# Conditioned attention layer with decaying temporal mix and quantized feed-forward

A Trainium2 kernel in raw Bass, and a series of changes to it. Each change is traced through the code, then its result is given.

The kernel handles 32 chunks of 128 rows, four in each of eight batches. At build time twelve Python generators, the streams, append instructions to five engine queues; each `yield` lists keys that must be in `T` before the stream resumes, and the loop picks the stream with the lowest `cost`. The waits of an appended op name semaphore tokens of ops appended earlier; `act`, `dve` and `pool` also wait for their own previous op. Matmul results go through six PSUM banks handed out by `ring`, plus the fixed banks `TB` and `SB`. On-chip buffers are reused in turn: `G` and `MOD` have two slots by batch parity, `ZQ` four by chunk, `X1` three by batch.

## The inputs

The reference program's inputs, by name, type and shape:

~~~text
x: float32 [8, 512, 256]
itok_B_0_7: int32 [8]
condB_tauraws: float32 [8]
cond_256: float32 [8, 64]
condB_bn2: float32 [8]
cond_1024: float32 [8, 256]
L0_cond_weight: float32 [8, 256, 256]
L0_cond_bias: float32 [8, 256]
L0_attn_Wq: float32 [256, 256]
L0_attn_Wk: float32 [256, 256]
L0_attn_Wv: float32 [256, 256]
L0_attn_Wo: float32 [256, 256]
L0_attn_G1: float32 [256, 16]
L0_attn_G2: float32 [16, 256]
L0_attn_gamma: float32 [256]
L0_attn_beta: float32 [256]
L0_attn_theta: float32 [16, 1, 16]
L0_cond2_tau_ctx: float32 []
L0_cond2_Wg: float32 [256, 512]
L0_cond2_bg: float32 [256]
L0_cond2_Wn1: float32 [64, 256]
L0_cond2_bn1: float32 [64]
L0_cond2_Wsoma: float32 [256, 256]
L0_cond2_bsoma: float32 [256]
L0_cond2_Wtemp: float32 [256, 256]
L0_cond2_btemp: float32 [256]
L0_cond2_Wout: float32 [256, 256]
L0_cond2_gamma: float32 [256]
L0_cond2_beta: float32 [256]
L0_ffn_w_gate: float32 [1024, 256]
L0_ffn_w_up: float32 [1024, 256]
L0_ffn_w_down: float32 [256, 1024]
~~~

## The kernel

This version passes the check below.

~~~python
import concourse.bass as bass
from concourse import mybir
from contextlib import ExitStack
import numpy as np
NB, NT, CH = 8, 512, 256
NJ = 4
P = 128
MAGIC = 12582912.0
WP = {}
_off = 0
for _n, _w in (("g1", 256), ("g2", 256), ("wo", 512), ("wg", 1024), ("wn1", 256), ("wsoma", 512), ("wtemp", 512),
               ("wout", 512), ("wn2", 8), ("bg", 2), ("bsoma", 2), ("btemp", 2), ("bn1", 1), ("taurow", 1)):
    WP[_n] = (_off, _off + _w)
    _off += _w
WPN = _off
BP = {}
_off = 0
for _n, _w in (("theta", 256), ("tau", 9), ("ga", 256), ("ba", 256), ("gc", 256), ("bc", 256), ("blend", 2048)):
    BP[_n] = (_off, _off + _w)
    _off += _w
BPN = _off
CP = {}
_off = 0
for _n, _w in (("ident", 128), ("mask", 128), ("diff", 128), ("smask", 256), ("ncol", 4), ("tail", 1), ("pexp", 512)):
    CP[_n] = (_off, _off + _w)
    _off += _w
CPN = _off
class Tok:
    def __init__(self, sem, value, at=0.0):
        self.sem, self.value, self.at = sem, value, at
class Queue:
    def __init__(self, sem, strict, lag):
        self.sem, self.strict, self.lag = sem, strict, lag
        self.rate = 2.1 if lag == 0.2 else 1.0
        self.count, self.items, self.seen, self.clock = 0, [], {}, 0.0
    def wait(self, *toks):
        for t in toks:
            if t is None:
                continue
            self.clock = max(self.clock, t.at)
            if self.seen.get(t.sem, 0) < t.value:
                self.seen[t.sem] = t.value
                self.items.append(lambda e, t=t: e.wait_ge(t.sem, t.value))
    def op(self, waits, *fns):
        if self.strict and self.count:
            self.wait(Tok(self.sem, self.count))
        self.wait(*waits)
        for f, cost in fns:
            self.clock += cost * self.rate
        for f, cost in fns[:-1]:
            self.items.append(f)
        self.count += 1
        last = fns[-1][0]
        self.items.append(lambda e: last(e).then_inc(self.sem, 1))
        return Tok(self.sem, self.count, self.clock + self.lag)
    def dma(self, waits, sem, value, fn):
        self.wait(*waits)
        self.items.append(lambda e: fn(e).then_inc(sem, 16))
        return Tok(sem, value, self.clock + 3.0)
class Bank:
    def __init__(self, ap):
        self.ap, self.free = ap, []
class Ring:
    def __init__(self, banks):
        self.banks = banks
    def take(self):
        b = min((b for b in self.banks if b.free is not None), key=lambda b: max([t.at for t in b.free], default=0.0))
        w, b.free = b.free, None
        return b, w
def build(nc, x, xT, condW, ids, wpack, wqkv, bpack, cpack, ffnw, out):
    f32, bf16, i32 = mybir.dt.float32, mybir.dt.bfloat16, mybir.dt.int32
    ALU = mybir.AluOpType
    ACT = mybir.ActivationFunctionType
    AX = mybir.AxisListType.X
    ctx = ExitStack()
    with ctx:
        def sb(name, shape, dt=f32):
            return ctx.enter_context(nc.sbuf_tensor(name, shape, dt))
        def sem(name):
            return ctx.enter_context(nc.semaphore(name))
        W = sb("W", [P, WPN])
        B = sb("B", [P, BPN])
        C = sb("C", [P, CPN])
        PX = C[0:32, CP["pexp"][0]:CP["pexp"][1]].rearrange("p (j t) -> p j t", j=4)
        IDS = sb("IDS", [1, NB], i32)
        WQ = sb("WQ", [P, 2, 1024])
        CS = sb("CS", [P, NJ, 512])
        L = sb("L", [P, 8, P])
        UBL = sb("UBL", [32, CH])
        END = sb("END", [P, 8])
        LA = sb("LA", [P, 16])
        ALC = sb("ALC", [P, 1])
        ONES = sb("ONES", [P, P])
        EPS = sb("EPS", [P, 2])
        HB = sb("HB", [P, 6])
        FW = sb("FW", [P, 3, 2048], bf16)
        WS = sb("WS", [P, 8])
        X = sb("X", [P, NJ, CH])
        XT = sb("XT", [P, 2, NT])
        CW = sb("CW", [P, 514])
        YT = sb("YT", [P, 2, NT])
        TH = sb("TH", [P, 2, 512])
        TG = sb("TG", [P, 3, CH])
        V = sb("V", [P, 2, 512])
        SQK = TH
        QP = sb("QP", [P, 2, 512])
        KP = sb("KP", [P, 2, 512])
        QT = sb("QT", [P, 2, 512])
        KT = sb("KT", [P, 2, 512])
        EB = sb("EB", [P, 4, 4, P])
        SS = sb("SS", [P, 2, CH])
        OT = sb("OT", [P, 2, 2, P])
        OG = sb("OG", [P, 2, CH])
        ON = OG
        BN = sb("BN", [P, 2, 6])
        MV = sb("MV", [P, 2, 2])
        RS = sb("RS", [P, 2, 2])
        X1 = sb("X1", [P, 3, NJ, CH])
        X1T = sb("X1T", [P, 2, 2, NT])
        CT = sb("CT", [P, 2, NT])
        WGT = sb("WGT", [P, 2, NT])
        GT = WGT
        H1 = sb("H1", [65, NT])
        MT = sb("MT", [P, 32])
        MOD = sb("MOD", [P, 2, NJ, 8])
        AP_ = sb("AP_", [P, NJ, 32])
        G = sb("G", [P, 2, NJ, CH])
        UB = sb("UB", [32, 2, CH])
        GD = sb("GD", [P, 2, 4, CH])
        SC1 = GD[:, 0, :, :].rearrange("p a b -> p (a b)")
        TT = sb("TT", [P, 2, NT])
        SM = sb("SM", [P, 2, NT])
        TP = sb("TP", [P, 2, NT])
        SG = TP
        BN2 = sb("BN2", [P, 4, 6])
        MV2 = sb("MV2", [P, 4, 2])
        RS2 = sb("RS2", [P, 4, 2])
        ZN = sb("ZN", [P, 4, CH])
        ZG = ZN
        ZM = ZN
        AM = sb("AM", [P, 8, 4])
        ZQ = sb("ZQ", [P, 4, CH], bf16)
        FT = sb("FT", [P, 2, 4])
        FH = sb("FH", [P, 1024])
        FS = FH
        HP = sb("HP", [P, 2, 1024])
        STG = HP[:, :, :].rearrange("p a b -> p (a b)")
        HM = sb("HM", [P, 1024], bf16)
        IDB = sb("IDB", [P, P], bf16)
        HQ = sb("HQ", [P, 2, 1024], bf16)
        banks = [ctx.enter_context(nc.psum_tensor(f"ps{i}", [P, 512], f32)) for i in range(8)]
        ring = Ring([Bank(b) for b in banks[:6]])
        TB = Bank(banks[6])
        SB = Bank(banks[7])
        pe, act, dve, pool, sp = (Queue(sem("s_" + n), n in ("act", "dve", "pool"), lag) for n, lag in (("pe", 0.25), ("act", 0.25), ("dve", 0.15), ("pool", 0.2), ("sp", 0)))
        s_w, s_b, s_c, s_i, s_f, s_u, s_q, s_b2, s_g = (sem("d" + n) for n in "wbcifuqBg")
        s_x = [sem(f"dx{i}") for i in range(NJ)]
        s_xt, s_cw = sem("dxt"), sem("dcw")
        s_o = [sem(f"do{i}") for i in range(12)]
        T = {}
        def got(*k):
            return T.get(k)
        def w_(n):
            return W[:, WP[n][0]:WP[n][1]]
        def b_(n):
            return B[:, BP[n][0]:BP[n][1]]
        def c_(n):
            return C[:, CP[n][0]:CP[n][1]]
        def size(a):
            n = 1
            for v in a.shape[1:]:
                n *= v
            return n
        def mm(o, l, r, start=True, stop=True):
            return (lambda e: e.matmul(o, l, r, start=start, stop=stop, skip_group_check=True),
                    size(r) * 0.42e-3 if r.dtype == bf16 else max(size(r) * 0.84e-3, size(l) * 1.1e-3))
        def tr(o, i):
            return lambda e: e.transpose(o, i, c_("ident")), 0.11
        def trb(o, i):
            return lambda e: e.transpose(o, i, IDB[:, :]), 0.06
        def half(bk):
            return bk.ap[:, :].bitcast(bf16)
        def af(o, i, f, bias=0.0, scale=1.0):
            return lambda e: e.activation(o, i, f, bias=bias, scale=scale), 0.1 + size(o) * 0.84e-3
        def el(o, fn):
            return fn, 0.08 + size(o) * 1.05e-3
        def tt(o, a, b, op):
            return el(o, lambda e: e.tensor_tensor(o, a, b, op))
        def ts(o, a, s1, op0, s2=None, op1=None):
            if op1 is None:
                return el(o, lambda e: e.tensor_scalar(o, a, s1, None, op0))
            return el(o, lambda e: e.tensor_scalar(o, a, s1, s2, op0, op1))
        def stt(o, a, s, b, op0, op1):
            return el(o, lambda e: e.scalar_tensor_tensor(o, a, s, b, op0, op1))
        def cp(o, a):
            return el(o, lambda e: e.tensor_copy(o, a))
        def rec(o, a):
            return el(o, lambda e: e.reciprocal(o, a))
        def red_(o, a, op, absolute=False):
            return el(a, lambda e: e.tensor_reduce(o, a, AX, op, apply_absolute_value=absolute))
        def ms(o, v):
            return el(o, lambda e: e.memset(o, v))
        def bst(o, a):
            return el(a, lambda e: e.bn_stats(o, a))
        def bag(o, a):
            return el(o, lambda e: e.bn_aggr(o, a))
        ident, mask = c_("ident"), c_("mask")
        t_i = sp.dma([], s_i, 16, lambda e: e.dma_start(IDS[:, :], ids))
        t_c = act.dma([], s_c, 16, lambda e: e.dma_start(C[:, :], cpack))
        t_b = act.dma([], s_b, 16, lambda e: e.dma_start(B[:, 0:BP["blend"][0]], bpack[0:BP["blend"][0]].partition_broadcast(P)))
        def load(b):
            v = 16 * (b + 1)
            def cw(e):
                r = e.value_load(IDS[0:1, b:b + 1], min_val=0, max_val=NB - 1)
                return e.dma_start(CW[:, :], condW[bass.ds(r, 1), :, :].rearrange("a p n -> (a p) n"))
            T["cw", b] = sp.dma([t_i, got("y", b - 1)], s_cw, v, cw)
            T["xt", b] = sp.dma([got("y", b - 1)], s_xt, v, lambda e: e.dma_start(XT[:, :, :], xT[b]))
        def load_x(b, j):
            T["x", b, j] = sp.dma([got("x1", 4 * (b - 1) + j)], s_x[j], 16 * (b + 1),
                                  lambda e: e.dma_start(X[:, j, :], x[b, :, j, :]))
        load(0)
        t_g = sp.dma([], s_g, 16, lambda e: e.dma_start(W[:, 0:512], wpack[:, 0:512]))
        t_wq = sp.dma([], s_q, 16, lambda e: e.dma_start(WQ[:, :, 0:768], wqkv))
        t_w = sp.dma([], s_w, 16, lambda e: e.dma_start(W[:, 512:], wpack[:, 512:]))
        for j in range(NJ):
            load_x(0, j)
        t_b2 = sp.dma([], s_b2, 16, lambda e: e.dma_start(B[:, BP["blend"][0]:], bpack[BP["blend"][0]:].partition_broadcast(P)))
        t_idb = dve.op([t_c], cp(IDB[:, :], c_("ident")))
        t_one = dve.op([], ms(ONES[:, :], 1.0))
        t_ap0 = dve.op([], ms(AP_[:, :, :], 0.0))
        t_v0 = dve.op([], ms(V[:, :, :], 0.0))
        t_h1 = dve.op([], ms(H1[64:65, :], 1.0))
        dve.op([], ms(EPS[:, 0:1], 4e-5))
        t_eps = dve.op([], ms(EPS[:, 1:2], -0.5))
        bk, fr = ring.take()
        g1, g2 = w_("g1")[0:16, :], w_("g2")[0:16, :]
        t1 = pe.op([t_g] + fr, *[mm(bk.ap[:, k * 256:(k + 1) * 256], g1[:, k * P:(k + 1) * P], g2) for k in range(2)])
        t_wg = act.op([t1], af(WQ[:, :, 768:1024], bk.ap[:, :].rearrange("p (k n) -> p k n", k=2), ACT.Copy))
        bk.free = [t_wg]
        TWO_PI = 6.283185307179586
        c1, c2 = 6.28125, 0.0019350051879882812
        c3 = TWO_PI - c1 - c2
        def rotation(j0, j1):
            n = (j1 - j0) * 256
            ang, red, rnd = STG[:, 0:n], STG[:, 1024:1024 + n], SC1[:, 0:n]
            t = None
            for j in range(j0, j1):
                t = dve.op([t_b, t_c, T.get(("cs", 0))], ts(ang[:, (j - j0) * 256:(j - j0 + 1) * 256], b_("theta"), c_("ncol")[:, j:j + 1], ALU.mult))
            t_s = T.get(("cs", 0))
            for cs, off in ((0, 0.25), (1, 0.0)):
                t = dve.op([t, t_s], ts(rnd, ang, 1.0 / TWO_PI, ALU.mult, off, ALU.add))
                t = dve.op([t], ts(rnd, rnd, MAGIC, ALU.add, MAGIC, ALU.subtract))
                t = dve.op([t], stt(red, rnd, -c1, ang, ALU.mult, ALU.add))
                t = dve.op([t], stt(red, rnd, -c2, red, ALU.mult, ALU.add))
                t = dve.op([t], stt(red, rnd, -c3, red, ALU.mult, ALU.add))
                t = dve.op([t], ts(red, red, off * TWO_PI, ALU.add, 3.1415925, ALU.min))
                t = dve.op([t], ts(red, red, -3.1415925, ALU.max))
                dst = CS[:, j0:j1, :].rearrange("p j (h c d) -> p j h c d", h=16, c=2)[:, :, :, cs, :]
                t_s = act.op([t], af(dst, red.rearrange("p (j h d) -> p j h d", j=j1 - j0, h=16), ACT.Sin))
            t = dve.op([t_s], ts(CS[:, j0:j1, :], CS[:, j0:j1, :], 0.5, ALU.mult))
            for j in range(j0, j1):
                T["cs", j] = t
        rotation(0, 1)
        t_half = dve.op([t_w], ts(HB[:, :], W[:, WP["bg"][0]:WP["bg"][0] + 6], 0.5, ALU.mult))
        bl = b_("blend").rearrange("p (d c) -> p d c", d=8)
        blc = b_("blend").rearrange("p (d c) -> p c d", d=8)
        def stream_tables():
            yield [("sqk", 0)]
            rotation(1, 4)
            yield [("rq", 0)]
            t0 = dve.op([], ms(LA[:, :], 0.0))
            t0 = dve.op([t_b], cp(LA[:, 0:9], b_("tau")))
            t0 = dve.op([t_w, t0], cp(LA[:, 9:10], w_("taurow")))
            p1, p2 = SC1[:, 0:16], SC1[:, 16:32]
            t1 = dve.op([t0, T["cs", 3]], stt(p1, LA[:, :], -1.0, LA[:, :], ALU.mult, ALU.max))
            t1 = act.op([t1], af(p2, p1, ACT.Exp, scale=-1.0))
            t1 = act.op([t1], af(p1, p2, ACT.Ln, bias=1.0))
            t1 = dve.op([t1], stt(LA[:, :], LA[:, :], 0.0, p1, ALU.max, ALU.add))
            t_la = dve.op([t1], ts(LA[:, :], LA[:, :], -1.0, ALU.mult))
            mx = STG[:, 0:256]
            t2 = dve.op([t_b2, T["cs", 3]], red_(mx, blc, ALU.max))
            t2 = dve.op([t2], tt(bl, bl, mx.unsqueeze(1).to_broadcast([P, 8, CH]), ALU.subtract))
            T["alc"] = act.op([t_la], af(ALC[:, :], LA[:, 8:9], ACT.Exp))
            for d in range(8):
                t1 = act.op([t_la, t_c], af(L[:, d, :], c_("diff"), ACT.Exp, scale=LA[:, d:d + 1]))
            T["end"] = act.op([t_la], af(END[:, :], LA[:, 0:8], ACT.Exp, scale=c_("tail")))
            T["px"] = act.op([t_la], af(PX[:, :, :], c_("pexp")[0:32, :].rearrange("p (j t) -> p j t", j=4), ACT.Exp,
                                        scale=LA[0:32, 9:10]))
            t2 = act.op([t2], af(bl, bl, ACT.Exp))
            T["L"] = dve.op([t1], tt(L[:, :, :], L[:, :, :], mask.unsqueeze(1).to_broadcast([P, 8, P]), ALU.mult))
            yield [("em", 1)]
            t2 = dve.op([t2], red_(mx, blc, ALU.add))
            t2 = dve.op([t2], rec(mx, mx))
            yield [("em", 2)]
            T["bl"] = dve.op([t2], tt(bl, bl, mx.unsqueeze(1).to_broadcast([P, 8, CH]), ALU.mult))
            T["ubl"] = None
            for j in range(NJ):
                T["ubl"] = act.dma([T["bl"]], s_u, 64,
                                   lambda e, j=j: e.dma_start(UBL[8 * j:8 * j + 8, :], B[0:1, BP["blend"][0]:BP["blend"][1]]
                                                              .rearrange("p (d c) -> p d c", d=8)))
        def ffn_weights():
            s = STG
            for n in range(3):
                yield ["bl"] if n == 0 else [("fw", n - 1)]
                td = sp.dma([T["bl"] if n == 0 else T["fw", n - 1]], s_f, 16 * (n + 1), lambda e, n=n: e.dma_start(s[:, :], ffnw[n]))
                T["wld", n] = td
                yield [("wld", n)]
                T["wsum", n] = dve.op([td], red_(WS[:, n:n + 1], s[:, :], ALU.add, True))
                yield [("wsum", n)]
                bk, fr = ring.take()
                t = pe.op([T["wsum", n], t_one] + fr, mm(bk.ap[:, 0:1], ONES[:, :], WS[:, n:n + 1]))
                T["ws", n] = t = dve.op([t], ts(WS[:, n:n + 1], bk.ap[:, 0:1], 1.0 / 262144, ALU.mult, 1e-5, ALU.max))
                bk.free = [t]
                t = dve.op([t], rec(WS[:, 3 + n:4 + n], WS[:, n:n + 1]))
                T["wq1", n] = t = dve.op([t], ts(s[:, :], s[:, :], WS[:, 3 + n:4 + n], ALU.mult, MAGIC, ALU.add))
                yield [("wq1", n)]
                T["wq2", n] = t = dve.op([t], ts(s[:, :], s[:, :], MAGIC + 1, ALU.min, MAGIC - 1, ALU.max))
                yield [("wq2", n)]
                T["fw", n] = dve.op([t], ts(FW[:, n, :], s[:, :], MAGIC, ALU.subtract))
            yield [("fw", 2)]
            t = dve.op([T["ws", 0], T["ws", 1]], stt(WS[:, 6:7], WS[:, 0:1], 0.5, WS[:, 1:2], ALU.mult, ALU.mult))
            T["ws", 3] = dve.op([T["ws", 0]], ts(WS[:, 7:8], WS[:, 0:1], 0.5, ALU.mult))
            T["ws", 4] = t
        NC = NB * NJ
        def N(*keys):
            return [k for k in keys if all(not isinstance(v, int) or v >= 0 for v in k[1:2])]
        def G_(*keys):
            return [T[k] for k in N(*keys)]
        def vheads(s):
            v = V[:, s, :]
            return bass.AP(v.tensor, v.offset, [list(v.ap[0]), [64, 8], [48, 2], [1, 16]])
        def vgroup(s, g):
            v = V[:, s, 128 * g:128 * g + 1]
            return bass.AP(v.tensor, v.offset, [list(v.ap[0]), [64, 2], [48, 2], [1, 16]])
        def stream_a():
            for b in range(NB):
                for o in range(2):
                    yield [("cw", b), ("xt", b)] + N(("proj", 4 * b - 1))
                    bk, fr = ring.take()
                    t = pe.op([T["cw", b], T["xt", b]] + fr,
                              *[mm(bk.ap[:, :], CW[:, h * 256 + o * P:h * 256 + (o + 1) * P], XT[:, h, :], h == 0, h == 1)
                                for h in range(2)])
                    ty = act.op([t] + G_(("proj", 4 * b - 1)), af(YT[:, o, :], bk.ap[:, :], ACT.Identity, bias=CW[:, 512 + o:513 + o]))
                    bk.free = [ty]
                T["y", b] = ty
                if b + 1 < NB:
                    load(b + 1)
                for j in range(NJ):
                    c = 4 * b + j
                    s, s3 = c % 2, c % 3
                    cols = slice(j * P, (j + 1) * P)
                    yield [("y", b)] + N(("rk", c - 2), ("rq", c - 2), ("og", c - 3), ("o", c - 2))
                    b1, f1 = ring.take()
                    b2, f2 = ring.take()
                    tp = pe.op([ty, t_wq, t_wg] + f1 + f2,
                               *[mm(bk.ap[:, :], YT[:, h, cols], WQ[:, h, n * 512:(n + 1) * 512], h == 0, h == 1)
                                 for n, bk in ((0, b1), (1, b2)) for h in range(2)])
                    T["proj", c] = tp
                    t1 = act.op([tp] + G_(("rk", c - 2), ("rq", c - 2)), af(TH[:, s, :], b1.ap[:, :], ACT.Tanh, scale=0.5))
                    T["tg", c] = act.op(G_(("og", c - 3)), af(TG[:, s3, :], b2.ap[:, 256:512], ACT.Tanh, scale=0.5))
                    T["v", c] = act.op([t_v0] + G_(("o", c - 2)), af(vheads(s), b2.ap[:, 0:256].rearrange("p (a w e) -> p a w e", a=8, w=2), ACT.Copy))
                    b2.free = [T["v", c]]
                    T["sqk", c] = tq = dve.op([t1], stt(SQK[:, s, :], TH[:, s, :], 1.0, b1.ap[:, :], ALU.add, ALU.mult))
                    b1.free = [tq]
                    yield [("sqk", c), ("cs", j)] + N(("qT", c - 2), ("smm", c - 2), ("kT", c - 2))
                    def rope(eng, dst, col, waits):
                        v = SQK[:, s, col:col + 256].rearrange("p (h d) -> p h d", h=16)
                        return eng.op(waits, tt(dst[:, s, :].rearrange("p (h c d) -> p h c d", h=16, c=2),
                                                v.unsqueeze(2).to_broadcast([P, 16, 2, 16]),
                                                CS[:, j, :].rearrange("p (h c d) -> p h c d", h=16, c=2), ALU.mult))
                    T["rk", c] = rope(pool, KP, 256, [tq, T["cs", j]] + G_(("kT", c - 2), ("smm", c - 2)))
                    T["rq", c] = rope(dve, QP, 0, [tq, T["cs", j]] + G_(("qT", c - 2)))
                    for nm, src, dst, rr in (("q", QP, QT, "rq"), ("k", KP, KT, "rk")):
                        yield [(rr, c)] + N(("e", c - 2), ("o", c - 2))
                        bk, fr = ring.take()
                        t = pe.op([T[rr, c], t_c] + fr, *[tr(bk.ap[:, g * P:(g + 1) * P], src[:, s, g * P:(g + 1) * P]) for g in range(4)])
                        T[nm + "T", c] = act.op([t] + G_(("e", c - 2), ("o", c - 2)), af(dst[:, s, :], bk.ap[:, :], ACT.Copy))
                        bk.free = [T[nm + "T", c]]
        def stream_b():
            for c in range(NC):
                j, s, s3 = c % 4, c % 2, c % 3
                yield [("qT", c), ("kT", c), ("v", c)] + N(("o", c - 1))
                eb = [ring.take() for _ in range(4)]
                te = pe.op([T["qT", c], T["kT", c]] + [w for _, fr in eb for w in fr],
                           *[mm(eb[i][0].ap[:, g * P:(g + 1) * P], KT[32 * i:32 * i + 32, s, g * P:(g + 1) * P],
                                QT[32 * i:32 * i + 32, s, g * P:(g + 1) * P]) for g in range(4) for i in range(4)])
                T["e", c] = te
                if j < NJ - 1:
                    t = pe.op([T["rk", c], T["v", c]] + G_(("ss", c - 1)),
                              *[mm(SB.ap[:, g * 64:(g + 1) * 64], KP[:, s, g * P:(g + 1) * P], vgroup(s, g),
                                   j == 0 and g == 0, g == 3) for g in range(4)])
                    T["smm", c] = t
                for i in range(4):
                    tm = dve.op([te] + G_(("o", c - 1)),
                                tt(EB[:, i, :, :], eb[i][0].ap[:, :].rearrange("p (g n) -> p g n", g=4),
                                   mask.unsqueeze(1).to_broadcast([P, 4, P]), ALU.mult))
                    eb[i][0].free = [tm]
                if j < NJ - 1:
                    T["ss", c] = dve.op([t] + G_(("o", c - 1)), tt(SS[:, s, :], SB.ap[:, 0:256], c_("smask"), ALU.mult))
                else:
                    T["ss", c] = T["ss", c - 1]
                T["em", c] = tm
                yield [("em", c)] + N(("wo", c - 2))
                bk, fr = ring.take()
                fns = []
                if j > 0:
                    fns += [mm(bk.ap[64 * (g % 2):64 * (g % 2) + 64, (g // 2) * P:(g // 2 + 1) * P],
                               SS[:, 1 - s, g * 64:(g + 1) * 64], QT[:, s, g * P:(g + 1) * P], g < 2, False) for g in range(4)]
                for w in range(2):
                    for p in range(8):
                        h = 2 * p + w
                        fns.append(mm(bk.ap[32 * (p % 4):32 * (p % 4) + 32, (p // 4) * P:(p // 4 + 1) * P],
                                      V[:, s, 64 * p + 32 * w:64 * p + 32 * w + 32], EB[:, h % 4, h // 4, :],
                                      j == 0 and w == 0 and p < 4, w == 1))
                to = pe.op([tm, T["v", c], T["qT", c]] + (G_(("ss", c - 1)) if j else []) + fr, *fns)
                T["o", c] = to
                if j == NJ - 1:
                    T["smm", c] = to
                T["ot", c] = act.op([to] + G_(("wo", c - 2)), af(OT[:, s, :, :], bk.ap[:, 0:256].rearrange("p (k n) -> p k n", k=2), ACT.Copy))
                bk.free = [T["ot", c]]
        def stream_c():
            wo = w_("wo").rearrange("p (k n) -> p k n", k=2)
            for c in range(NC):
                b, j, s = c // 4, c % 4, c % 2
                cols = slice(j * P, (j + 1) * P)
                yield [("o", c), ("x", b, j)]
                T["xb", c] = pool.op([T["x", b, j], t_b], tt(X[:, j, :], X[:, j, :], b_("ba"), ALU.add))
                yield [("ot", c), ("tg", c)] + N(("x1", c - 2))
                bk, fr = ring.take()
                T["wo", c] = t = pe.op([T["ot", c], t_w] + fr, *[mm(bk.ap[:, 0:256], OT[:, s, h, :], wo[:, h, :], h == 0, h == 1) for h in range(2)])
                T["og", c] = t = dve.op([t, T["tg", c]] + G_(("x1", c - 2)), stt(OG[:, s, :], TG[:, c % 3, :], 1.0, bk.ap[:, 0:256], ALU.add, ALU.mult))
                bk.free = [t]
                t = dve.op([t], bst(BN[:, s, :], OG[:, s, :]))
                t = dve.op([t] + G_(("on", c - 2)), bag(MV[:, s, :], BN[:, s, :]))
                t = pool.op([t, t_eps] + G_(("on", c - 2)), ts(RS[:, s, 0:1], MV[:, s, 1:2], EPS[:, 0:1], ALU.add))
                T["rs", c] = pool.op([t], tt(RS[:, s, 1:2], RS[:, s, 0:1], EPS[:, 1:2], ALU.pow))
                yield [("rs", c)] + N(("st", c - 12))
                T["on", c] = t = dve.op([T["rs", c]], ts(ON[:, s, :], OG[:, s, :], MV[:, s, 0:1], ALU.subtract, RS[:, s, 1:2], ALU.mult))
                t = pool.op([t, t_b], tt(ON[:, s, :], ON[:, s, :], b_("ga"), ALU.mult))
                T["x1", c] = t = pool.op([t, T["xb", c]] + G_(("st", c - 12)), tt(X1[:, b % 3, j, :], ON[:, s, :], X[:, j, :], ALU.add))
                if b + 1 < NB:
                    load_x(b + 1, j)
                yield [("x1", c)] + N(("gt", b - 2, 1), ("soma", b - 2, 1))
                bk, fr = ring.take()
                t = pe.op([t] + fr, *[tr(bk.ap[:, g * P:(g + 1) * P], X1[:, b % 3, j, g * P:(g + 1) * P]) for g in range(2)])
                T["x1t", c] = act.op([t] + G_(("gt", b - 2, 1), ("soma", b - 2, 1)),
                                     af(X1T[:, b % 2, :, cols], bk.ap[:, 0:256].rearrange("p (k n) -> p k n", k=2), ACT.Copy))
                bk.free = [T["x1t", c]]
        def stream_d():
            wn1 = w_("wn1").rearrange("p (k n) -> p k n", k=2)
            wg = w_("wg").rearrange("p (k n) -> p k n", k=4)
            wsoma = w_("wsoma").rearrange("p (k n) -> p k n", k=2)
            for b in range(NB):
                k = b % 2
                yield [("x1t", 4 * b + 3), "alc", "end"] + N(("wg", b - 1, 1), ("mod", b - 1))
                tx = T["x1t", 4 * b + 3]
                bk, fr = ring.take()
                t = pe.op([tx, t_w] + fr, *[mm(bk.ap[:, :], wn1[:, h, :], X1T[:, k, h, :], h == 0, h == 1) for h in range(2)])
                T["h1", b] = act.op([t, t_h1] + G_(("mod", b - 1)), af(H1[0:64, :], bk.ap[0:64, :], ACT.Gelu, bias=w_("bn1")[0:64, :]))
                bk.free = [T["h1", b]]
                for h in range(2):
                    T["ctx", b] = dve.op([tx, T["alc"]] + G_(("wg", b - 1, 1)), el(CT[:, h, :], lambda e, h=h, k=k: e.tensor_tensor_scan(
                        CT[:, h, :], ALC[:, 0:1].to_broadcast([P, NT]), X1T[:, k, h, :], 0.0, ALU.mult, ALU.add)))
                yield [("h1", b)] + N(("modv", b - 1), ("gd", 4 * (b - 2) + 3), ("u", b - 1))
                bk, fr = ring.take()
                T["mod", b] = t = pe.op([T["h1", b]] + fr, *[mm(bk.ap[:, j * 8:(j + 1) * 8], H1[0:65, j * P:(j + 1) * P], w_("wn2")[0:65, :]) for j in range(4)])
                t = act.op([t] + G_(("modv", b - 1)), af(MT[:, :], bk.ap[:, 0:32], ACT.Tanh, scale=0.5))
                bk.free = [t]
                T["modv", b] = tmod = dve.op([t] + G_(("gd", 4 * (b - 2) + 3), ("apd", b - 1)),
                                             ts(MOD[:, k, :, :], MT[:, :].rearrange("p (j d) -> p j d", j=4), 0.25, ALU.mult, 0.5, ALU.add))
                for j in range(NJ):
                    T["apd", b] = dve.op([tmod, T["end"], t_ap0] + G_(("u", b - 1)), tt(AP_[:, j, 8 * j:8 * j + 8], MOD[:, k, j, :], END[:, :], ALU.mult))
                for o in range(2):
                    yield [("ctx", b)] + N(("gtr", 4 * (b - 1) + 3))
                    bk, fr = ring.take()
                    T["wg", b, o] = t = pe.op([tx, T["ctx", b]] + fr,
                                              *[mm(bk.ap[:, :], wg[:, h, o * P:(o + 1) * P],
                                                   X1T[:, k, h, :] if h < 2 else CT[:, h - 2, :], h == 0, h == 3) for h in range(4)])
                    t = act.op([t, t_half] + G_(("gtr", 4 * (b - 1) + 3)), af(WGT[:, o, :], bk.ap[:, :], ACT.Tanh, bias=HB[:, o:o + 1], scale=0.5))
                    bk.free = [t]
                    T["gt", b, o] = dve.op([t], stt(GT[:, o, :], WGT[:, o, :], 1.0, X1T[:, k, o, :], ALU.add, ALU.mult))
                for o in range(2):
                    yield N(("sg", b - 1, 1))
                    bk, fr = ring.take()
                    T["soma", b, o] = t = pe.op([tx] + fr, *[mm(bk.ap[:, :], wsoma[:, h, o * P:(o + 1) * P], X1T[:, k, h, :], h == 0, h == 1) for h in range(2)])
                    T["sm", b, o] = act.op([t] + G_(("sg", b - 1, 1)), af(SM[:, o, :], bk.ap[:, :], ACT.Gelu, bias=w_("bsoma")[:, o:o + 1]))
                    bk.free = [T["sm", b, o]]
                for j in range(NJ):
                    yield [("gt", b, 1)] + N(("gd", 4 * (b - 2) + j), ("u", b - 2))
                    bk, fr = ring.take()
                    T["gtr", 4 * b + j] = t = pe.op([T["gt", b, 1]] + fr, *[tr(bk.ap[:, o * P:(o + 1) * P], GT[:, o, j * P:(j + 1) * P]) for o in range(2)])
                    T["g", 4 * b + j] = act.op([t] + G_(("gd", 4 * (b - 2) + j), ("u", b - 2)), af(G[:, k, j, :], bk.ap[:, 0:256], ACT.Copy))
                    bk.free = [T["g", 4 * b + j]]
                yield [("g", 4 * b + 3), ("apd", b), "ubl"] + N(("tmp", 4 * (b - 2) + 3))
                bk, fr = ring.take()
                T["u", b] = t = pe.op([T["apd", b]] + [T["g", 4 * b + j] for j in range(4)] + fr,
                                      *[mm(bk.ap[0:32, 0:256], AP_[:, j, :], G[:, k, j, :], j == 0, j == 3) for j in range(4)])
                T["ub", b] = dve.op([t, T["ubl"]] + G_(("tmp", 4 * (b - 2) + 3)), tt(UB[:, k, :], bk.ap[0:32, 0:256], UBL[:, :], ALU.mult))
                bk.free = [T["ub", b]]
        def stream_e():
            for c in range(NC):
                b, j = c // 4, c % 4
                k = b % 2
                bk = TB
                for q in range(2):
                    if q == 0:
                        yield [("g", c), ("modv", b), "bl"] + N(("tmpq", c - 1, q))
                    else:
                        yield N(("tmpq", c - 1, q), ("temp", b - 1, 1))
                    for d in range(4):
                        t = dve.op([T["g", c], T["modv", b], T["bl"]] + G_(("tmpq", c - 1, q)),
                                   stt(GD[:, q, d, :], bl[:, 4 * q + d, :], MOD[:, k, j, 4 * q + d:4 * q + d + 1], G[:, k, j, :], ALU.mult, ALU.mult))
                    T["gdq", c, q] = t
                    if q == 1:
                        T["gd", c] = t
                    yield [("gdq", c, q)] + ([("ub", b)] if q else [])
                    fns = []
                    for o in range(2):
                        oc = slice(o * P, (o + 1) * P)
                        for d in range(4):
                            fns.append(mm(bk.ap[:, oc], GD[:, q, d, oc], L[:, 4 * q + d, :], q == 0 and o == 0 and d == 0, False))
                        if j and q:
                            fns.append(mm(bk.ap[:, oc], UB[0:8 * j, k, oc], PX[0:8 * j, j, :], False, False))
                    T["tmpq", c, q] = pe.op([T["gdq", c, q], T["L"], T["px"]] + ([T["ub", b]] if q else bk.free), *fns)
                T["tmp", c] = T["tmpq", c, 1]
                T["tt", c] = act.op([T["tmp", c]] + G_(("temp", b - 1, 1)),
                                    af(TT[:, :, j * P:(j + 1) * P], bk.ap[:, 0:256].rearrange("p (k n) -> p k n", k=2), ACT.Copy))
                bk.free = [T["tt", c]]
        def stream_f():
            wtemp = w_("wtemp").rearrange("p (k n) -> p k n", k=2)
            wout = w_("wout").rearrange("p (k n) -> p k n", k=2)
            for b in range(NB):
                for o in range(2):
                    yield [("tt", 4 * b + 3), ("sm", b, o)] + N(("wout", 4 * (b - 1) + 3))
                    bk, fr = ring.take()
                    T["temp", b, o] = t = pe.op([T["tt", 4 * b + 3]] + fr, *[mm(bk.ap[:, :], wtemp[:, h, o * P:(o + 1) * P], TT[:, h, :], h == 0, h == 1) for h in range(2)])
                    t = act.op([t, t_half] + G_(("wout", 4 * (b - 1) + 3)), af(TP[:, o, :], bk.ap[:, :], ACT.Tanh, bias=HB[:, 4 + o:5 + o], scale=0.5))
                    bk.free = [t]
                    T["sg", b, o] = dve.op([t, T["sm", b, o]], stt(SG[:, o, :], TP[:, o, :], 1.0, SM[:, o, :], ALU.add, ALU.mult))
                for j in range(NJ):
                    c = 4 * b + j
                    s = c % 4
                    yield [("sg", b, 1)] + N(("ztr", c - 4))
                    bk, fr = ring.take()
                    T["wout", c] = t = pe.op([T["sg", b, 1]] + fr, *[mm(bk.ap[:, 0:256], SG[:, h, j * P:(j + 1) * P], wout[:, h, :], h == 0, h == 1) for h in range(2)])
                    T["zc", c] = act.op([t] + G_(("ztr", c - 4)), af(ZN[:, s, :], bk.ap[:, 0:256], ACT.Copy))
                    bk.free = [T["zc", c]]
                    t = dve.op([T["zc", c]], bst(BN2[:, s, :], ZN[:, s, :]))
                    t = dve.op([t] + G_(("zn", c - 4)), bag(MV2[:, s, :], BN2[:, s, :]))
                    t = pool.op([t, t_eps] + G_(("zn", c - 4)), ts(RS2[:, s, 0:1], MV2[:, s, 1:2], EPS[:, 0:1], ALU.add))
                    T["rs2", c] = pool.op([t], tt(RS2[:, s, 1:2], RS2[:, s, 0:1], EPS[:, 1:2], ALU.pow))
        def stream_g():
            for c in range(NC):
                s, a = c % 4, c % 8
                yield [("rs2", c), ("zc", c)] + N(("fin", c - 8))
                T["zn", c] = t = dve.op([T["zc", c], T["rs2", c]], ts(ZN[:, s, :], ZN[:, s, :], MV2[:, s, 0:1], ALU.subtract, RS2[:, s, 1:2], ALU.mult))
                t = dve.op([t], tt(ZG[:, s, :], ZN[:, s, :], b_("gc"), ALU.mult))
                t = dve.op([t], tt(ZG[:, s, :], ZG[:, s, :], b_("bc"), ALU.add))
                t = dve.op([t] + G_(("fin", c - 8)), red_(AM[:, a, 0:1], ZG[:, s, :], ALU.max, True))
                t = dve.op([t], ts(AM[:, a, 1:2], AM[:, a, 0:1], 1e-5, ALU.max, 1.0 / 127, ALU.mult))
                t = dve.op([t], rec(AM[:, a, 2:3], AM[:, a, 1:2]))
                T["zm", c] = t = dve.op([t], ts(ZM[:, s, :], ZG[:, s, :], AM[:, a, 2:3], ALU.mult, MAGIC, ALU.add))
        def stream_g2():
            for c in range(NC):
                s = c % 4
                yield [("zm", c)] + N(("gu", c - 4))
                bk, fr = ring.take()
                T["ztr", c] = t = pe.op([T["zm", c]] + fr, *[tr(bk.ap[:, g * P:(g + 1) * P], ZM[:, s, g * P:(g + 1) * P]) for g in range(2)])
                T["zq", c] = act.op([t] + G_(("gu", c - 4)), af(ZQ[:, c % 4, :], bk.ap[:, 0:256], ACT.Copy, bias=-MAGIC))
                bk.free = [T["zq", c]]
        def stream_h():
            wgt = FW[:, 0, :].rearrange("p (k n) -> p k n", k=2)
            wup = FW[:, 1, :].rearrange("p (k n) -> p k n", k=2)
            for c in range(NC):
                s, a = c % 2, c % 8
                for n in range(2):
                    nc_ = slice(n * 512, (n + 1) * 512)
                    yield [("zq", c), ("ws", 3), ("fw", 2)] + N(("fin", c - 2), ("hm", c - 2), ("hp", c - 1, n))
                    if n == 0:
                        tf0 = dve.op([T["zm", c], T["ws", 3]] + G_(("fin", c - 2)), tt(FT[:, s, 0:1], AM[:, a, 1:2], WS[:, 7:8], ALU.mult))
                        tf = dve.op([], stt(AM[:, a, 3:4], AM[:, a, 1:2], AM[:, a, 1:2], WS[:, 6:7], ALU.mult, ALU.mult))
                    b1, f1 = ring.take()
                    b2, f2 = ring.take()
                    t = pe.op([T["zq", c], T["fw", 0], T["fw", 1]] + f1 + f2,
                              *[mm(bk.ap[:, :], ZQ[:, c % 4, h * P:(h + 1) * P], w[:, h, nc_], h == 0, h == 1)
                                for bk, w in ((b1, wgt), (b2, wup)) for h in range(2)])
                    if n == 1:
                        T["gu", c] = t
                    t = act.op([t, tf0] + G_(("hp", c - 1, n)), af(FH[:, nc_], b1.ap[:, :], ACT.Tanh, scale=FT[:, s, 0:1]))
                    t = dve.op([t], stt(FS[:, nc_], FH[:, nc_], 1.0, b1.ap[:, :], ALU.add, ALU.mult))
                    b1.free = [t]
                    T["hp", c, n] = t = dve.op([t, T["fw", 2]] + G_(("hm", c - 2)), tt(HP[:, s, nc_], FS[:, nc_], b2.ap[:, :], ALU.mult))
                    b2.free = [t]
                yield [("hp", c, 1)] + N(("htr", c - 1))
                t = dve.op([t], red_(FT[:, s, 1:2], HP[:, s, :], ALU.max, True))
                t = dve.op([t, tf], ts(FT[:, s, 1:2], FT[:, s, 1:2], AM[:, a, 3:4], ALU.mult, 1e-5, ALU.max))
                t = dve.op([t], rec(FT[:, s, 2:3], FT[:, s, 1:2]))
                t = dve.op([t], ts(FT[:, s, 2:3], FT[:, s, 2:3], AM[:, a, 3:4], ALU.mult, 127.0, ALU.mult))
                T["fq", c] = dve.op([T["ws", 2], t], ts(FT[:, s, 3:4], FT[:, s, 1:2], WS[:, 2:3], ALU.mult, 1.0 / 127, ALU.mult))
                t = pool.op([t], ts(HP[:, s, :], HP[:, s, :], FT[:, s, 2:3], ALU.mult, MAGIC, ALU.add))
                T["hm", c] = pool.op([t] + G_(("htr", c - 1)), ts(HM[:, :], HP[:, s, :], -MAGIC, ALU.add, 1.0, ALU.mult))
        def stream_i():
            wdn = FW[:, 2, :].rearrange("p (k n) -> p k n", k=8)
            for c in range(NC):
                b, j, s = c // 4, c % 4, c % 2
                yield [("hm", c)] + N(("dn", c - 2))
                for n in range(2):
                    bk, fr = ring.take()
                    T["htr", c] = t2 = pe.op([T["hm", c]] + fr, *[trb(half(bk)[:, g * P:(g + 1) * P], HM[:, n * 512 + g * P:n * 512 + (g + 1) * P]) for g in range(4)])
                    T["hq", c] = th = act.op([t2] + G_(("dn", c - 2)), af(HQ[:, s, n * 512:(n + 1) * 512], half(bk)[:, 0:512], ACT.Copy))
                    bk.free = [th]
                yield [("hq", c)]
                bk, fr = ring.take()
                T["dn", c] = t = pe.op([T["hq", c], T["fw", 2]] + fr, *[mm(bk.ap[:, 0:256], HQ[:, s, i * P:(i + 1) * P], wdn[:, i, :], i == 0, i == 7) for i in range(8)])
                T["fin", c] = t = dve.op([t, T["fq", c]] + [T["x1t", c]], stt(X1[:, b % 3, j, :], bk.ap[:, 0:256], FT[:, s, 3:4], X1[:, b % 3, j, :], ALU.mult, ALU.add))
                bk.free = [t]
                T["st", c] = sp.dma([t], s_o[c % 12], 16 * (c // 12 + 1), lambda e, b=b, j=j: e.dma_start(out[b, j], X1[:, b % 3, j, :]))
        def stream_w():
            yield from ffn_weights()
        streams = [[g(), None] for g in (stream_i, stream_h, stream_g2, stream_g, stream_f, stream_e, stream_d, stream_c, stream_b, stream_a, stream_w, stream_tables)]
        for g in streams:
            g[1] = next(g[0])
        while streams:
            best = None
            for n, g in enumerate(streams):
                if g[1] is not None and any(k not in T for k in g[1]):
                    continue
                ready = max([T[k].at for k in g[1] or []], default=0.0)
                start = max(ready + 2.0, pe.clock)
                cost = (start, n)
                if best is None or cost < best[0]:
                    best = (cost, g)
            assert best is not None, [g[1] for g in streams]
            g = best[1]
            try:
                g[1] = next(g[0])
            except StopIteration:
                streams.remove(g)
        sp.wait(*[T["st", c] for c in range(20, 32)])
        act.wait(Tok(s_u, 64))
        block = ctx.enter_context(nc.Block())
        @block.sync
        def _(e):
            for f in sp.items:
                f(e)
        @block.gpsimd
        def _(e):
            for f in pool.items:
                f(e)
        @block.vector
        def _(e):
            for f in dve.items:
                f(e)
        @block.scalar
        def _(e):
            for f in act.items:
                f(e)
        @block.tensor
        def _(e):
            for f in pe.items:
                f(e)
def _cols(a, k):
    a = np.asarray(a)
    return np.ascontiguousarray(a.reshape(k, P, -1).transpose(1, 0, 2).reshape(P, -1))
def _pad(a):
    a = np.asarray(a)
    o = np.zeros((P, a.shape[1]), a.dtype)
    o[:a.shape[0]] = a
    return o
def _wide(a):
    o = np.zeros((a.shape[0], P), a.dtype)
    o[:, :a.shape[1]] = a
    return o
def _constants():
    p, f = np.arange(P)[:, None], np.arange(P)[None, :]
    pe = np.zeros((P, NJ, P), np.float32)
    for r in range(32):
        for J in range(NJ):
            pe[r, J] = np.maximum(128 * (J - r // 8 - 1) + np.arange(P) + 1, 0)
    parts = {
        "ident": np.eye(P), "mask": (f >= p) * 1.0, "diff": np.maximum(f - p, 0),
        "smask": (p // 32 == (np.arange(256)[None, :] % 64) // 16) * 1.0,
        "ncol": p + 128 * np.arange(4)[None, :], "tail": 127 - p, "pexp": pe.reshape(P, 512),
    }
    return np.concatenate([np.asarray(parts[n], np.float32) for n in CP], axis=1)
def kernel(**inputs):
    import concourse.bacc as _bacc
    from concourse import mybir as _mybir
    from concourse.bass_utils import run_bass_kernel_spmd as _run
    a = {n: np.asarray(v) for n, v in inputs.items()}
    x = a["x"]
    cwt = a["L0_cond_weight"].transpose(0, 2, 1).reshape(8, 2, P, 256).transpose(0, 2, 1, 3).reshape(8, P, 512)
    cwb = a["L0_cond_bias"].reshape(8, 2, P).transpose(0, 2, 1)
    wp = {
        "wo": _cols(a["L0_attn_Wo"], 2), "wg": _cols(a["L0_cond2_Wg"].T, 4), "wn1": _cols(_wide(a["L0_cond2_Wn1"].T), 2),
        "wsoma": _cols(a["L0_cond2_Wsoma"].T, 2), "wtemp": _cols(a["L0_cond2_Wtemp"].T, 2),
        "wout": _cols(a["L0_cond2_Wout"].T, 2), "g1": _pad(a["L0_attn_G1"].T), "g2": _pad(a["L0_attn_G2"]),
        "wn2": _pad(np.concatenate([a["cond_256"].T, a["condB_bn2"][None, :]], axis=0)),
        "bg": _cols(a["L0_cond2_bg"][:, None], 2), "bsoma": _cols(a["L0_cond2_bsoma"][:, None], 2),
        "btemp": _cols(a["L0_cond2_btemp"][:, None], 2), "bn1": _pad(a["L0_cond2_bn1"][:, None]),
        "taurow": _pad(np.tile(a["condB_tauraws"], 4)[:, None]),
    }
    bp = {"theta": a["L0_attn_theta"], "tau": np.concatenate([a["condB_tauraws"], a["L0_cond2_tau_ctx"].reshape(1)]),
          "ga": a["L0_attn_gamma"], "ba": a["L0_attn_beta"], "gc": a["L0_cond2_gamma"], "bc": a["L0_cond2_beta"],
          "blend": a["cond_1024"]}
    arrays = {
        "x": x.reshape(8, 4, P, 256).transpose(0, 2, 1, 3),
        "xT": x.transpose(0, 2, 1).reshape(8, 2, P, 512).transpose(0, 2, 1, 3),
        "condW": np.concatenate([cwt, cwb], axis=2),
        "ids": a["itok_B_0_7"].reshape(1, 8),
        "wpack": np.concatenate([wp[n] for n in WP], axis=1),
        "wqkv": np.concatenate([a["L0_attn_Wq"], a["L0_attn_Wk"], a["L0_attn_Wv"]], axis=1).reshape(2, P, 768).transpose(1, 0, 2),
        "bpack": np.concatenate([bp[n].reshape(-1) for n in BP]),
        "cpack": _constants(),
        "ffnw": np.stack([_cols(a["L0_ffn_w_gate"].T, 2), _cols(a["L0_ffn_w_up"].T, 2), _cols(a["L0_ffn_w_down"].T, 8)]),
    }
    arrays = {n: np.ascontiguousarray(v) for n, v in arrays.items()}
    nc = _bacc.Bacc("TRN2", target_bir_lowering=False, num_devices=1)
    args = [nc.dram_tensor(n, v.shape, _mybir.dt.from_np(v.dtype), kind="ExternalInput").ap() for n, v in arrays.items()]
    o = nc.dram_tensor("out", (8, 4, P, 256), _mybir.dt.float32, kind="ExternalOutput").ap()
    build(nc, *args, o)
    r = _run(nc, [arrays], core_ids=[0])
    return np.asarray(r.results[0]["out"]).reshape(8, 512, 256)
~~~

## The check

Each version is built for the chip and then run in the instruction-level simulator with its race detector on. The run must end, and the outputs must be finite and agree with the reference within bounds. A version can fail by a data race (a PSUM bank conflict among them), a semaphore race, a deadlock, NaN or inf, wrong values, a read of memory that it has not written, or a refusal by the build. The simulator fills memory that was never written with NaN and refuses most reads of bytes that still belong to an earlier tile.

## Change 1, to the kernel above

~~~diff
--- before.py
+++ after.py
@@ -510,9 +510,7 @@
                     for d in range(4):
                         t = dve.op([T["g", c], T["modv", b], T["bl"]] + G_(("tmpq", c - 1, q)),
                                    stt(GD[:, q, d, :], bl[:, 4 * q + d, :], MOD[:, k, j, 4 * q + d:4 * q + d + 1], G[:, k, j, :], ALU.mult, ALU.mult))
-                    T["gdq", c, q] = t
-                    if q == 1:
-                        T["gd", c] = t
+                    T["gd", c] = T["gdq", c, q] = t
                     yield [("gdq", c, q)] + ([("ub", b)] if q else [])
                     fns = []
                     for o in range(2):
~~~

The change sets `T["gd", c]` together with `T["gdq", c, q]` after each half of the `GD` products, where before it was set only at `q == 1`. Two things are to be checked: whether `stream_d` rewrites `MOD[:, k]` only after the `q == 1` products have read it, and whether its copy into `G[:, k, j]` comes only after those same products.

`MOD[:, k, :, :]` alternates by batch parity, so `T["modv", b]` overwrites what batch b-2 used, last read by the products of chunk 4(b-2)+3. Writer and readers are all on `dve`, where each op waits for the one before. `stream_d` gets there after its iteration b-1, whose `yield N(("sg", b - 1, 1))` asked for the `sg` key of batch b-2. `stream_f` records that key only after `("tt", 4 * b + 3)`, which `stream_e` sets behind its `q` loop. For b = 2 this is `("tt", 3)`: both halves of chunk 3 are queued, so the rewrite follows them.

The copy into `G[:, k, j, :]` runs on `act` and waits on `("gd", 4 * (b - 2) + j)`. It stands after the `soma` yield of its own iteration, which needs the `sg` key of batch b-1, so `stream_e` has finished batch b-1. Every `gd` entry of batch b-2 then holds the `q == 1` token, and reaching that `dve` count covers all eight products. The `q == 0` value is never read here.

Verdict: it passes the check.

Result: the version passed the check.

## Change 2, on top of change 1

~~~diff
--- before.py
+++ after.py
@@ -519,7 +519,7 @@
                             fns.append(mm(bk.ap[:, oc], GD[:, q, d, oc], L[:, 4 * q + d, :], q == 0 and o == 0 and d == 0, False))
                         if j and q:
                             fns.append(mm(bk.ap[:, oc], UB[0:8 * j, k, oc], PX[0:8 * j, j, :], False, False))
-                    T["tmpq", c, q] = pe.op([T["gdq", c, q], T["L"], T["px"]] + ([T["ub", b]] if q else bk.free), *fns)
+                    T["tmpq", c, q] = pe.op([T["gd", c], T["L"], T["px"]] + ([T["ub", b]] if q else bk.free), *fns)
                 T["tmp", c] = T["tmpq", c, 1]
                 T["tt", c] = act.op([T["tmp", c]] + G_(("temp", b - 1, 1)),
                                     af(TT[:, :, j * P:(j + 1) * P], bk.ap[:, 0:256].rearrange("p (k n) -> p k n", k=2), ACT.Copy))
@@ -624,8 +624,8 @@
                 if g[1] is not None and any(k not in T for k in g[1]):
                     continue
                 ready = max([T[k].at for k in g[1] or []], default=0.0)
-                start = max(ready + 2.0, pe.clock)
-                cost = (start, n)
+                start = max(ready, pe.clock)
+                cost = (start, -n)
                 if best is None or cost < best[0]:
                     best = (cost, g)
             assert best is not None, [g[1] for g in streams]
~~~

The change makes the `TB` matmuls wait on `T["gd", c]` instead of `T["gdq", c, q]`, drops the 2.0 from `start`, and breaks ties toward the highest stream index. Two things are to be checked: whether `T["gd", c]` at each such wait is the token of the `GD` half being read, and whether `stream_d` rewrites `G` and `MOD` only after the `q == 1` products read them.

`stream_e` alone assigns `T["gd", c]`, in `T["gd", c] = T["gdq", c, q] = t`. One `yield` later the `TB` matmuls read it, and no other stream writes that key meanwhile. At q = 0 it is the fourth product into `GD[:, 0]`, at q = 1 the fourth into `GD[:, 1]`. Since `dve` waits on itself, one count covers all four; each wait names the half being read.

For batch 3, `MOD` is rewritten after `stream_d` passed iteration 2 and its yield on `("sg", 1, 1)`; that key follows `("tt", 7)`, set after both halves of chunk 7. The `G` copies come later still, behind `("sg", 2, 1)`. These are keys in `yield` lists, so the pick rule cannot bypass them, and the entry read is the `q == 1` token.

The new pick order leaves the rest ordered: apart from `gd`, no key of `T` is assigned again after a `yield`, so a wait on any other key names the same op under any order. Each segment frees its banks before yielding, and `stream_b` takes the most, four of six. Waits name only recorded ops, so none can be circular. `T["gu", c]` is set only under `if n == 1:`, so a `ZQ` slot is rewritten after both halves.

Verdict: it passes the check.

Result: the version passed the check.

## Change 3, on top of change 2

~~~diff
--- before.py
+++ after.py
@@ -582,8 +582,7 @@
                     t = pe.op([T["zq", c], T["fw", 0], T["fw", 1]] + f1 + f2,
                               *[mm(bk.ap[:, :], ZQ[:, c % 4, h * P:(h + 1) * P], w[:, h, nc_], h == 0, h == 1)
                                 for bk, w in ((b1, wgt), (b2, wup)) for h in range(2)])
-                    if n == 1:
-                        T["gu", c] = t
+                    T["gu", c] = t
                     t = act.op([t, tf0] + G_(("hp", c - 1, n)), af(FH[:, nc_], b1.ap[:, :], ACT.Tanh, scale=FT[:, s, 0:1]))
                     t = dve.op([t], stt(FS[:, nc_], FH[:, nc_], 1.0, b1.ap[:, :], ALU.add, ALU.mult))
                     b1.free = [t]
@@ -625,7 +624,7 @@
                     continue
                 ready = max([T[k].at for k in g[1] or []], default=0.0)
                 start = max(ready, pe.clock)
-                cost = (start, -n)
+                cost = (max(start, pe.clock + 1.0), n)
                 if best is None or cost < best[0]:
                     best = (cost, g)
             assert best is not None, [g[1] for g in streams]
~~~

The change records `T["gu", c]` after each half of the gate and up matmuls, and picks streams by `max(start, pe.clock + 1.0)` with ties to the lowest index. Two things are to be checked: whether `stream_g2` copies into a `ZQ` slot only after the `n == 1` matmuls have read it, and whether `stream_d` rewrites `G` and `MOD` only after the `q == 1` products read them.

`stream_h` starts chunk 0 only with `("ws", 3)` in `T`, but its matmuls wait on `T["zq", c], T["fw", 0], T["fw", 1]`, so `pe.clock` is not raised to that time. `stream_w`, index 10, loses every tie at `pe.clock + 1.0`. The others run to their stops: c at chunk 12 on `("st", 0)`, f at 8 on `("ztr", 4)`, g2 at 4 on `("gu", 0)` alone. After the last matmul of `stream_w`, three 2048-element `dve` passes of 2.23 remain.

The first half costs `pe` 4 × 0.215 = 0.86 and sets `("gu", 0)`. The second half costs the time of `("ws", 3)`, over 6.6 past that matmul; g2 costs the floor, 1.86 past the old `pe.clock`. There is no tie, and g2 goes first. Its `act` copy of chunk 4 into `ZQ` slot 0 waits for its transposes and the first half, not for the `n == 1` matmuls queued behind, which still read slot 0.

`G` and `MOD` hold: `stream_d` rewrites them behind an `sg` key that follows both `q` halves.

Verdict: it fails with a data race.

Result: the version failed with a data race.

~~~text
RaceCondition: Single-core race (core 0)
WRITE(ZQ) without proper synchronization with prior op READ(ZQ) which is PE instruction #1200, but this WRITE is only synchronized with PE instructions through #1197.
Prior Instruction I-7778 :  PE Matmult out=[dt.float32@ps1_set:[[512, 128], [1, 512]]] in=[dt.bfloat16@FW_set+2560:[[6144, 128], [1, 512]], dt.bfloat16@ZQ_set:[[1024, 128], [1, 128]]] start_tensor_calc=True stop_tensor_calc=False tile_size=(128, 128) tile_position=(0, 0) 
Current Instruction I-5170 : ACT Activation wait:S[s_pe]>=207 out=[dt.bfloat16@ZQ_set:[[1024, 128], [1, 256]]] in=[dt.float32@ps0_set:[[512, 128], [1, 256]], -12582912, 1, 0] func=ActivationFunctionType.Copy  update:S[s_act]++1
~~~
